# A change to a kernel

A Trainium2 kernel in raw Bass. Each change is traced through the code before it is run; then its result is given, and at the end why.

## The inputs

From the reference program:

~~~python
kernel_name = 'mk_adaln_d1_jaxref_r2_1c199f'
~~~

The reference program's inputs, by name, type and shape:

~~~text
L0_attn_x: float32 [1, 8192, 512]
L0_attn_Wq: float32 [1024, 512]
L0_attn_Wk: float32 [1024, 512]
L0_attn_Wv: float32 [1024, 512]
L0_attn_Wo: float32 [512, 1024]
L0_attn_Wg: float32 [1024, 512]
L0_attn_Wog: float32 [1024, 512]
L0_attn_Wd: float32 [16, 512]
L0_attn_bd: float32 [16]
L0_attn_norm_w: float32 [1024]
L0_ffn_W_r: float32 [512, 512]
L0_ffn_W_k: float32 [512, 512]
L0_ffn_W_v: float32 [512, 512]
L0_ffn_mu_r: float32 [512]
L0_ffn_mu_k: float32 [512]
L0_c: float32 [1, 512]
L0_wmod: float32 [512, 3072]
~~~

## The kernel

This version passes the check below. Parts that the changes do not touch are left out, as marked.

~~~python
from contextlib import ExitStack
import concourse.bass as bass
from concourse import mybir
F32 = mybir.dt.float32
F32R = mybir.dt.float32r
ALU = mybir.AluOpType
ACT = mybir.ActivationFunctionType
P = 128
DM = 512
HID = 1024
H = 16
DH = HID // H
TOK = 8192
CH = 128
NC = 2
T = NC * CH
NT = TOK // T
KD = DM // P
NP = HID // P
LN_EPS = 1e-5
RMS_EPS = 1.1920928955078125e-07
SA, CA, GA, SB, CB, GB = range(6)
def hold(eng, sem, value):
    if isinstance(value, int) and value <= 0:
        return
    eng.wait_ge(sem, value)
def signals(nc, ctx, prefix, names):
    return {n: ctx.enter_context(nc.semaphore(f"{prefix}_{n}")) for n in names.split()}
def three_passes(nc, out, w_hi, w_lo, x_hi, x_lo, first, last):
    nc.tensor.matmul(out, w_hi, x_hi, start=first, stop=False)
    nc.tensor.matmul(out, w_hi, x_lo, start=False, stop=False)
    return nc.tensor.matmul(out, w_lo, x_hi, start=False, stop=last)
def norm_parts(nc, ctx, name, sets):
    n = {"s": signals(nc, ctx, name, "x stats mv var_eps rstd xn")}
    for part, shape in (("x", [P, NC, DM]), ("stats", [P, sets, NC, 6]), ("mv", [P, sets, NC, 2]),
                        ("var_eps", [P, sets, NC]), ("rstd", [P, sets, NC])):
        n[part] = ctx.enter_context(nc.sbuf_tensor(f"{name}_norm_{part}", shape, F32))
    return n
def prepare(nc, t, jobs, name, norm=None, x_first=None, first=None):
    NS, NB = 4, 4
    is_mod = [len(job) == 2 for job in jobs]
    scales = [not m and job[1] is not None for m, job in zip(is_mod, jobs)]
    before = lambda flags, n: sum(flags[:n])
    banks_before = lambda n: 4 * (n - before(is_mod, n))
    with ExitStack() as ctx:
        stage = [ctx.enter_context(nc.sbuf_tensor(f"{name}_stage{n}", [P, 4, 512], F32)) for n in range(NS)]
        scaled = ctx.enter_context(nc.sbuf_tensor(f"{name}_scaled", [P, 4, 512], F32))
        sign = ctx.enter_context(nc.sbuf_tensor(f"{name}_sign", [P, 4, KD], F32))
        sums = ctx.enter_context(nc.sbuf_tensor(f"{name}_sums", [P, 2, 512], F32))
        bank = [ctx.enter_context(nc.psum_tensor(f"{name}_ps{n}", [P, 512], F32)) for n in range(NB)]
        mod_ps = [ctx.enter_context(nc.psum_tensor(f"{name}_mod{n}", [P, 512], F32)) for n in range(2)]
        s = signals(nc, ctx, name, "turned hi lo scaled read sum mod_out gate step "
                    "small filled masks exp one silu wd wd_hi mu")
        loaded = [ctx.enter_context(nc.semaphore(f"{name}_loaded{n}")) for n in range(NS)]
        if first:
            NV = 2 * KD + NP
            wd_rows = ctx.enter_context(nc.sbuf_tensor("wd_rows", [H, DM], F32))
            vec_rows = ctx.enter_context(nc.sbuf_tensor("vec_rows", [NV, P], F32))
            c_col = ctx.enter_context(nc.sbuf_tensor("c_col", [P, KD], F32))
            silu = ctx.enter_context(nc.sbuf_tensor("silu", [P, 3, KD], F32))
            wd_ps = ctx.enter_context(nc.psum_tensor("wd_ps", [P, 512], F32))
        block = ctx.enter_context(nc.Block())
        @block.sync
        def _(sp):
            for n, job in enumerate(jobs):
                if n >= NS:
                    m = n - NS
                    if scales[m]:
                        sp.wait_ge(s["scaled"], before(scales, m + 1))
                    else:
                        sp.wait_ge(s["read"], m + 1)
                sp.dma_start(stage[n % NS][:, :, :], job[0]).then_inc(loaded[n % NS], 16)
# ... lines 73 to 82 left out
        def _(pe):
            if first:
                pe.wait_ge(s["masks"], 1)
            for n, job in enumerate(jobs):
# ... lines 87 to 95 left out
                if scales[n]:
                    pe.wait_ge(s["scaled"], before(scales, n + 1))
                else:
                    pe.wait_ge(loaded[n % NS], 16 * (n // NS + 1))
                src = scaled if scales[n] else stage[n % NS]
                for k in range(4):
                    m = banks_before(n) + k
# ... lines 103 to 116 left out
        def bank_ready(eng, n, k):
            if k < 3:
                eng.wait_ge(s["turned"], 3 * (n - before(is_mod, n)) + k + 1)
            else:
                eng.wait_ge(s["read"], n + 1)
        @block.gpsimd
        def _(pool):
# ... lines 124 to 136 left out
            for n, job in enumerate(jobs):
                if scales[n]:
# ... lines 139 to 144 left out
                    for r in range(4):
                        last = nc.gpsimd.tensor_scalar(scaled[:, r, :], stage[n % NS][:, r, :], job[1][:, r:r + 1],
                                                       1.0, ALU.mult, ALU.mult)
                    last.then_inc(s["scaled"], 1)
        @block.scalar
        def _(act):
# ... lines 151 to 154 left out
            for n, job in enumerate(jobs):
                if is_mod[n]:
                    continue
                for k, (hi, _, col_scale) in enumerate(job[2]):
                    m = banks_before(n) + k
                    bank_ready(act, n, k)
                    if col_scale is None:
                        nc.scalar.copy(hi, bank[m % NB][:, :]).then_inc(s["hi"], 1)
                    else:
                        nc.scalar.activation(hi, bank[m % NB][:, :], ACT.Copy, scale=col_scale).then_inc(s["hi"], 1)
        @block.vector
        def _(dve):
            if first:
# ... lines 168 to 175 left out
                dve.wait_ge(s["one"], 2)
                nc.vector.tensor_tensor(t["silu_c"][:, :], c_col[:, :], silu[:, 2, :], ALU.mult).then_inc(s["silu"], 1)
            def finish_mod(n):
                v, m = jobs[n][1], before(is_mod, n)
# ... lines 180 to 184 left out
                if v in (CA, CB):
                    nc.vector.tensor_scalar(t["ca1" if v == CA else "cb1"][:, :], g, 1.0, None, ALU.add)
                if v in (GA, GB):
                    nc.vector.tensor_scalar(sign[:, 0, :], g, 0.0, 2.0, ALU.is_ge, ALU.mult)
                    nc.vector.scalar_tensor_tensor(out=sign[:, 1, :], in0=g, scalar=-1.0, in1=g, op0=ALU.mult,
                                                   op1=ALU.max).then_inc(s["step"], 1)
                    dve.wait_ge(s["step"], 2 * gates + 1)
                    nc.vector.tensor_scalar(sign[:, 2, :], sign[:, 1, :], 0.25, None, ALU.max)
                    nc.vector.tensor_scalar(sign[:, 3, :], sign[:, 0, :], -1.0, None, ALU.add).then_inc(s["step"], 1)
                    dve.wait_ge(s["step"], 2 * gates + 2)
                    nc.vector.tensor_tensor(t["ga" if v == GA else "gb"][:, :], sign[:, 2, :], sign[:, 3, :],
                                            ALU.mult).then_inc(s["gate"], 1)
                    dve.wait_ge(s["gate"], gates + 1)
            unfinished = None
            for n, job in enumerate(jobs):
# ... lines 200 to 211 left out
                if n == 4 and norm:
                    dve.wait_ge(norm["s"]["rstd"], 1)
                    for c in range(NC):
                        nc.vector.tensor_scalar(norm["x"][:, c, :], norm["x"][:, c, :], norm["mv"][:, 0, c, 0:1],
                                                norm["rstd"][:, 0, c:c + 1], ALU.subtract,
                                                ALU.mult).then_inc(norm["s"]["xn"], 1)
                if is_mod[n]:
                    m = before(is_mod, n)
                    dve.wait_ge(loaded[n % NS], 16 * (n // NS + 1))
                    for k in range(KD):
                        rows, weight = stage[n % NS][:, k, :], t["silu_c"][:, k:k + 1]
                        if k == 0:
                            if first:
                                dve.wait_ge(s["silu"], 1)
                            nc.vector.tensor_scalar(sums[:, m % 2, :], rows, weight, None, ALU.mult).then_inc(s["sum"], 1)
                        else:
                            dve.wait_ge(s["sum"], KD * m + k)
                            nc.vector.scalar_tensor_tensor(out=sums[:, m % 2, :], in0=rows, scalar=weight, in1=sums[:, m % 2, :],
                                                           op0=ALU.mult, op1=ALU.add).then_inc(s["sum"], 1)
                    if unfinished is not None:
                        finish_mod(unfinished)
                    unfinished = n
                    continue
                if unfinished is not None:
                    finish_mod(unfinished)
                    unfinished = None
                for k, (hi, lo, col_scale) in enumerate(job[2]):
                    m = banks_before(n) + k
                    dve.wait_ge(s["hi"], m + 1)
                    if col_scale is None:
                        nc.vector.tensor_tensor(lo, bank[m % NB][:, :], hi.bitcast(F32),
                                                ALU.subtract).then_inc(s["lo"], 1)
                    else:
                        nc.vector.scalar_tensor_tensor(out=lo, in0=bank[m % NB][:, :], scalar=col_scale,
                                                       in1=hi.bitcast(F32), op0=ALU.mult,
                                                       op1=ALU.subtract).then_inc(s["lo"], 1)
                if n == 1 and first:
# ... lines 249 to 257 left out
                    dve.wait_ge(s["mu"], 1)
                    nc.vector.tensor_scalar(t["one_minus_mu"][:, :, :], t["mu"][:, :, :], -1.0, 1.0, ALU.mult, ALU.add)
KINDS = "gqk"
VZ = (512 + H) // 2
USES = [(kind, b) for b in range(4) for kind in KINDS] + [("v", b) for b in range(4)]
USES += [(kind, b) for b in range(4, NP) for kind in KINDS] + [("v", 4), ("v", 5)]
BY_ACT = [u for u in USES if u[0] != "k"]
NU, NA = len(USES), len(BY_ACT)
def attention_pass(nc, t, W, norm, x_v, o_v, h_v, cum_v, cum_b):
    with ExitStack() as ctx:
        def sb(name, shape, dt=F32):
            return ctx.enter_context(nc.sbuf_tensor(name, shape, dt))
        def ps(name, shape):
            return ctx.enter_context(nc.psum_tensor(name, shape, F32))
# ... lines 272 to 278 left out
        o = sb("o", [P, 2, NC, CH])
        prob = sb("prob", [P, 2, 4, CH])
        g_raw = sb("g_raw", [P, NC * H])
        sb("q_filler", [P, 16])
# ... lines 283 to 295 left out
        psB = ps("psB", [P, 2, 4, CH])
        psS, psX, psN = psB[:, :, 0:2, :], psB[:, 0, 2:4, :], psB[0:2 * NC * H, 1, 2, :]
        psQ = ps("psQ", [P, 4, CH])
        psI, psK = psQ[:, 0:2, :], psQ[:, 2:4, :]
# ... lines 300 to 303 left out
        s = signals(nc, ctx, "a", "xT hT h_hi h_lo h_kept zb softin e1 l soft g_raw cum w_new n_turned n_out n_rows "
                 "cur proj by_act k e mask score prob kT kw inc mid state held ready gla inter o zero")
        s.update(norm["s"])
        store = [ctx.enter_context(nc.semaphore(f"a_store{n}")) for n in range(2)]
        spread = [ctx.enter_context(nc.semaphore(f"a_spread{n}")) for n in range(4)]
        grow = [ctx.enter_context(nc.semaphore(f"a_grow{n}")) for n in range(2)]
        block = ctx.enter_context(nc.Block())
        def evacuated(eng, i, u):
            if u < 0:
                i, u = i - 1, u + NU
                if isinstance(i, int) and i < 0:
                    return
            kind, b = USES[u]
            if kind == "k":
                hold(eng, s["k"], NP * i + b + 1)
            else:
                hold(eng, s["by_act"], NA * i + BY_ACT.index(USES[u]) + 1)
        def proj_done(i, use):
            return NU * i + USES.index(use) + 1
        def act_done(i, use):
            return NA * i + BY_ACT.index(use) + 1
        def spread_rows(sp, i, p):
            hold(sp, s["e"], NP * i + p - 3)
            sp.dma_start(cum_rows[:, p % 4, :, :].rearrange("p (c h) t -> p c h t", c=NC),
                         cum_b[i, 0, :, 2 * p:2 * p + 2, :].unsqueeze(0).to_broadcast([P, NC, 2, CH])
                         ).then_inc(spread[p % 4], 16)
        def grow_rows(sp, i, p):
            hold(sp, s["inter"], NP * i + p - 1)
            for h in range(2):
                sp.dma_start(grown[h * DH:(h + 1) * DH, p % 2, :, :],
                             cum_b[i, 1, :, 2 * p + h, :].unsqueeze(0).to_broadcast([DH, NC, CH])
                             ).then_inc(grow[p % 2], 16)
# ... lines 336 to 357 left out
                if p == 0 and proj:
                    sp.wait_ge(s["h_lo"], KD * (i + 1))
                    for part, h in enumerate((h_hi, h_lo)):
                        sp.dma_start(h_v[i, :, part, :, :], h[:, :, :].bitcast(F32)).then_inc(s["h_kept"], 16)
        @block.sync
        def _(sp):
            sp_tile(sp, 0, False, True, True)
            sp_tile(sp, 1, True, True, True)
            with sp.Fori(2, NT - 1) as i:
                sp_tile(sp, i, True, True, True)
            sp_tile(sp, NT - 1, True, True, False)
            sp_tile(sp, NT, True, False, False)
            for n in range(2):
                sp.wait_ge(store[n], 16 * NP // 2 * NT)
            sp.wait_ge(s["h_kept"], 32 * NT)
        def project(i, kind, b, pe):
            u = USES.index((kind, b))
            bank = psJ[u % 2]
            evacuated(pe, i, u - 2)
            for k in range(KD):
                if u == 0:
                    pe.wait_ge(s["h_lo"], KD * i + k + 1)
                if kind == "v":
                    c, at, n = (b // 2, b % 2 * VZ, VZ) if b < 4 else (b - 4, 0, 512)
                    hh, hl = (a[:, k, c * CH:(c + 1) * CH] for a in (h_hi, h_lo))
                    wh, wl = (a[:, k, at:at + n] for a in W["v0" if b < 4 else "v1"])
                    last = three_passes(nc, bank[:, 0:n], hh, hl, wh, wl, k == 0, k == KD - 1)
                else:
                    wh, wl = (a[:, k, b * P:(b + 1) * P] for a in W[kind])
                    last = three_passes(nc, bank[:, 0:T], wh, wl, h_hi[:, k, :], h_lo[:, k, :], k == 0, k == KD - 1)
            last.then_inc(s["proj"], 1)
        def turn_x(pe, n):
            pe.wait_ge(s["xn"], NC * (n + 1))
            hold(pe, s["hT"], KD * n)
            hold(pe, s["w_new"], n)
            for k in range(KD):
                for c in range(NC):
                    last = nc.tensor.transpose(psT[:, k, c * CH:(c + 1) * CH], x[:, c, k * P:(k + 1) * P],
                                               t["ident"][:, :])
                last.then_inc(s["xT"], 1)
        def weigh_v(pe, n, p):
            pe.wait_ge(s["prob"], n + 1)
            hold(pe, s["o"], n)
            for c in range(NC):
                for h in range(2):
                    last = nc.tensor.matmul(psO[h * DH:(h + 1) * DH, c, :],
                                            v[:, c, p * P + h * DH:p * P + (h + 1) * DH],
                                            prob[:, p % 2, 2 * h + c, :], start=True, stop=True,
                                            tile_position=(0, h * DH))
            last.then_inc(s["gla"], 1)
        def pe_tile(pe, i, gla, proj, prep, opens=False):
            j = i - 1
            for p in range(NP):
                n = NP * j + p
                if gla:
                    pe.wait_ge(s["k"], n + 1)
                    hold(pe, s["prob"], n)
                    if p == 7 and proj:
                        pe.wait_ge(s["n_out"], i + 1)
                    for c in range(NC):
                        last = nc.tensor.transpose(psX[:, c, :], kg[:, p, c * CH:(c + 1) * CH], t["ident"][:, :])
                    last.then_inc(s["kT"], 1)
                if p == 6 and proj:
                    pe.wait_ge(s["g_raw"], i + 1)
                    for n3, m in enumerate(("upto", "after", "ones")):
                        last = nc.tensor.matmul(psC[:, n3 * NC * H:(n3 + 1) * NC * H], t[m][:, :], g_raw[:, :],
                                                start=True, stop=True)
                    last.then_inc(s["cum"], 1)
                if p == 0 and gla:
                    project(j, "v", 4, pe)
                if p > 0 and proj:
                    project(i, "g", p - 1, pe)
                if gla:
                    if p > 0 or not opens:
                        weigh_v(pe, n - 1, (p - 1) % NP)
                    pe.wait_ge(s["kw"], n + 1)
                    hold(pe, s["inter"], n)
                    pe.wait_ge(s["by_act"], act_done(j, ("q", p)))
                    pe.wait_ge(s["by_act"], act_done(j, ("v", 5 if p > 3 else 3)))
                    for c in range(NC):
                        for h in range(2):
                            r = slice(h * DH, (h + 1) * DH)
                            last = nc.tensor.matmul(psK[r, c, r], kw[:, c, r],
                                                    v[:, c, p * P + h * DH:p * P + (h + 1) * DH],
                                                    start=True, stop=True, tile_position=(0, h * DH))
                    last.then_inc(s["inc"], 1)
                    for c in range(NC):
                        for b in range(2):
                            for h in range(2):
                                r, rows = slice(h * DH, (h + 1) * DH), slice(b * DH, (b + 1) * DH)
                                last = nc.tensor.matmul(psS[rows, h, c, :], kg[r, p, c * CH + b * DH:c * CH + (b + 1) * DH],
                                                        q[r, p, c * CH:(c + 1) * CH], start=True, stop=True,
                                                        tile_position=(h * DH, b * DH))
                    last.then_inc(s["score"], 1)
                    nc.tensor.matmul(psI[:, 0, :], state[:, p, :], q[:, p, 0:CH], start=True,
                                     stop=True).then_inc(s["held"], 1)
                if p == 0 and gla:
                    project(j, "v", 5, pe)
                if p > 0 and proj:
                    project(i, "q", p - 1, pe)
                    if p == 6:
                        pe.wait_ge(s["w_new"], i + 1)
                    project(i, "k", p - 1, pe)
                if gla:
                    pe.wait_ge(s["state"], n + 1)
                    nc.tensor.matmul(psI[:, 1, :], mid[:, :], q[:, p, CH:T], start=True,
                                     stop=True).then_inc(s["ready"], 1)
                if p == 4 and proj:
                    for b in range(4):
                        project(i, "v", b, pe)
                if p == 6 and proj:
                    nc.tensor.transpose(psN, w_new[:, 0:2, :].rearrange("p a b -> p (a b)"),
                                        t["ident"][:, :]).then_inc(s["n_turned"], 1)
                if p == 6 and prep:
                    turn_x(pe, i + 1)
            if proj:
                for kind in KINDS:
                    project(i, kind, NP - 1, pe)
        @block.tensor
        def _(pe):
            turn_x(pe, 0)
            pe_tile(pe, 0, False, True, True)
            pe_tile(pe, 1, True, True, True, True)
            with pe.Fori(2, NT - 1) as i:
                pe_tile(pe, i, True, True, True)
            pe_tile(pe, NT - 1, True, True, False)
            pe_tile(pe, NT, True, False, False)
            weigh_v(pe, NP * NT - 1, NP - 1)
        def affine_h(act, n):
            hold(act, s["h_lo"], KD * n)
            for k in range(KD):
                act.wait_ge(s["xT"], KD * n + 2 * (k // 2) + 2)
                nc.scalar.activation(hT[:, k, :], psT[:, k, :], ACT.Identity, bias=t["mod"][:, SA, k:k + 1],
                                     scale=t["ca1"][:, k:k + 1]).then_inc(s["hT"], 1)
        def round_h(act, i):
            act.wait_ge(s["hT"], KD * (i + 1))
            hold(act, s["proj"], NU * i)
            hold(act, s["h_kept"], 32 * i)
            for k in range(KD):
                nc.scalar.copy(h_hi[:, k, :], hT[:, k, :]).then_inc(s["h_hi"], 1)
        def copy_v(act, i, b):
            bank = psJ[USES.index(("v", b)) % 2]
            act.wait_ge(s["proj"], proj_done(i, ("v", b)))
            hold(act, s["gla"], NP * (i - 1) + (4 if b < 4 else 8))
            if b >= 4:
                last = nc.scalar.copy(v[:, b - 4, 512:HID], bank[:, :])
            elif b % 2 == 0:
                last = nc.scalar.copy(v[:, b // 2, 0:VZ], bank[:, 0:VZ])
            else:
                nc.scalar.copy(v[:, b // 2, VZ:512], bank[:, 0:512 - VZ])
                last = nc.scalar.copy(zt[:, 0, b // 2, :], bank[:, 512 - VZ:VZ])
            last.then_inc(s["by_act"], 1)
        def copy_g(act, i, b):
            act.wait_ge(s["proj"], proj_done(i, ("g", b)))
            hold(act, s["k"], NP * i + b - 1)
            nc.scalar.activation(gate[:, b % 2, :], psJ[USES.index(("g", b)) % 2][:, 0:T], ACT.Tanh,
                                 scale=0.5).then_inc(s["by_act"], 1)
        def softplus(act, i):
            act.wait_ge(s["softin"], i + 1)
            nc.scalar.activation(zt[:, 0, :, :], zt[:, 2, :, :], ACT.Exp).then_inc(s["e1"], 1)
            act.wait_ge(s["e1"], i + 1)
            nc.scalar.activation(zt[:, 2, :, :], zt[:, 0, :, :], ACT.Ln, bias=1.0).then_inc(s["l"], 1)
        def copy_q(act, i, b):
            act.wait_ge(s["proj"], proj_done(i, ("q", b)))
            hold(act, s["ready"], NP * (i - 1) + b + 1)
            nc.scalar.copy(q[:, b, :], psJ[USES.index(("q", b)) % 2][:, 0:T]).then_inc(s["by_act"], 1)
        def turn_decay(act, i):
            act.wait_ge(s["cum"], i + 1)
            hold(act, s["cur"], i)
            nc.scalar.activation(w_new[:, 0, :], psC[:, 0:NC * H], ACT.Copy, scale=-1.0)
            nc.scalar.activation(w_new[:, 1:4, :], psC.rearrange("p (a b) -> p a b", a=3),
                                 ACT.Exp).then_inc(s["w_new"], 1)
        def act_tile(act, i, gla, proj, prep):
            j = i - 1
            for p in range(NP):
                n = NP * j + p
                if gla:
                    act.wait_ge(s["mask"], n + 1)
                    hold(act, s["gla"], n - 1)
                    if p == 0:
                        act.wait_ge(s["cur"], i)
                    for c in range(NC):
                        for h in range(2):
                            last = nc.scalar.activation(prob[:, p % 2, 2 * h + c, :], cum_rows[:, p % 4, 2 * c + h, :], ACT.Exp,
                                                        bias=w_cur[:, 0, c, 2 * p + h:2 * p + h + 1], scale=-1.0)
                    last.then_inc(s["e"], 1)
                    if p == 6 and proj:
                        turn_decay(act, i)
                    if p == 1:
                        copy_v(act, j, 5)
                if p == 0 and gla:
                    copy_v(act, j, 4)
                if p == 0 and proj:
                    round_h(act, i)
                if p > 0 and proj:
                    copy_g(act, i, p - 1)
                    if p == 5:
                        softplus(act, i)
                    copy_q(act, i, p - 1)
                if p == 4 and proj:
                    for b in range(4):
                        copy_v(act, i, b)
                if p == 6 and proj and not gla:
                    turn_decay(act, i)
                if p == 7 and prep:
                    affine_h(act, i + 1)
            if proj:
                copy_g(act, i, NP - 1)
                copy_q(act, i, NP - 1)
        @block.scalar
        def _(act):
            affine_h(act, 0)
            act_tile(act, 0, False, True, True)
            act_tile(act, 1, True, True, True)
            with act.Fori(2, NT - 1) as i:
                act_tile(act, i, True, True, True)
            act_tile(act, NT - 1, True, True, False)
            act_tile(act, NT, True, False, False)
        def norm_stats(dve, n):
            dve.wait_ge(s["x"], 16 * (n + 1))
            for c in range(NC):
                last = nc.vector.bn_stats(stats[:, c, :], x[:, c, :])
            last.then_inc(s["stats"], 1)
            dve.wait_ge(s["stats"], n + 1)
            nc.vector.memset(tick[:, 0:1], 0.0)
            for c in range(NC):
                last = nc.vector.bn_aggr(mv[:, c, :], stats[:, c, :])
            last.then_inc(s["mv"], 1)
            dve.wait_ge(s["mv"], n + 1)
            nc.vector.tensor_scalar(var_eps[:, :], mv[:, :, 1], LN_EPS, None, ALU.add).then_inc(s["var_eps"], 1)
        def norm_x(dve, n):
            dve.wait_ge(s["rstd"], n + 1)
            for c in range(NC):
                nc.vector.tensor_scalar(x[:, c, :], x[:, c, :], mv[:, c, 0:1], rstd[:, c:c + 1], ALU.subtract,
                                        ALU.mult).then_inc(s["xn"], 1)
        def rest_h(dve, i, k):
            dve.wait_ge(s["h_hi"], KD * i + k + 1)
            nc.vector.tensor_tensor(h_lo[:, k, :], hT[:, k, :], h_hi[:, k, :].bitcast(F32),
                                    ALU.subtract).then_inc(s["h_lo"], 1)
        def gate_k(dve, i, b):
            dve.wait_ge(s["by_act"], act_done(i, ("g", b)))
            dve.wait_ge(s["proj"], proj_done(i, ("k", b)))
            hold(dve, s["ready"], NP * (i - 1) + b + 1)
            nc.vector.scalar_tensor_tensor(out=kg[:, b, :], in0=gate[:, b % 2, :], scalar=1.0,
                                           in1=psJ[USES.index(("k", b)) % 2][:, 0:T], op0=ALU.add,
                                           op1=ALU.mult).then_inc(s["k"], 1)
        def add_o(dve, n, p, j):
            dve.wait_ge(s["gla"], n + 1)
            dve.wait_ge(s["inter"], n + 1)
            hold(dve, store[p % 2], 16 * (NP // 2 * j + p // 2))
            nc.vector.tensor_tensor(o[:, p % 2, :, :], inter[:, :, :], psO[:, :, :], ALU.add).then_inc(s["o"], 1)
        def dve_tile(dve, i, gla, proj, prep, opens=False):
            j = i - 1
            for p in range(NP):
                n = NP * j + p
                if p == 5 and proj:
                    dve.wait_ge(s["by_act"], act_done(i, ("v", 3)))
                    nc.vector.tensor_tensor(zt[:, 1, :, :], zt[:, 0, :, :],
                                            t["bd"][:, :].unsqueeze(1).to_broadcast([P, NC, H]),
                                            ALU.add).then_inc(s["zb"], 1)
                    dve.wait_ge(s["zb"], i + 1)
                    nc.vector.scalar_tensor_tensor(out=zt[:, 2, :, :], in0=zt[:, 1, :, :], scalar=-1.0,
                                                   in1=zt[:, 1, :, :], op0=ALU.mult, op1=ALU.min).then_inc(s["softin"], 1)
                if gla:
                    if p == 0:
                        dve.wait_ge(s["cur"], i)
                    dve.wait_ge(s["kT"], n + 1)
                    hold(dve, s["inc"], n)
                    nc.vector.tensor_tensor(
                        kw[:, :, :].rearrange("p c (h d) -> p c h d", h=2),
                        psX.rearrange("p c (h d) -> p c h d", h=2),
                        w_cur[:, 2, :, 2 * p:2 * p + 2].unsqueeze(3).to_broadcast([P, NC, 2, DH]),
                        ALU.mult).then_inc(s["kw"], 1)
                    dve.wait_ge(s["e"], n + 1)
                    dve.wait_ge(s["score"], n + 1)
                    nc.vector.tensor_tensor(prob[:, p % 2, :, :].rearrange("p (h c) t -> p h c t", h=2),
                                            prob[:, p % 2, :, :].rearrange("p (h c) t -> p h c t", h=2), psS, ALU.mult).then_inc(s["prob"], 1)
                    if p > 0 or not opens:
                        add_o(dve, n - 1, (p - 1) % NP, j if p else j - 1)
                    dve.wait_ge(s["held"], n + 1)
                    hold(dve, s["ready"], n)
                    for h in range(2):
                        r = slice(h * DH, (h + 1) * DH)
                        last = nc.vector.scalar_tensor_tensor(
                            out=mid[r, r], in0=state[r, p, r], scalar=w_cur[r, 3, 0, 2 * p + h:2 * p + h + 1],
                            in1=psK[r, 0, r], op0=ALU.mult, op1=ALU.add)
                    last.then_inc(s["mid"], 1)
                if gla:
                    dve.wait_ge(s["mid"], n + 1)
                    for h in range(2):
                        r = slice(h * DH, (h + 1) * DH)
                        last = nc.vector.scalar_tensor_tensor(
                            out=state[r, p, r], in0=mid[r, r], scalar=w_cur[r, 3, 1, 2 * p + h:2 * p + h + 1],
                            in1=psK[r, 1, r], op0=ALU.mult, op1=ALU.add)
                    last.then_inc(s["state"], 1)
                if p == 0 and proj:
                    for k in range(2 if gla else KD):
                        rest_h(dve, i, k)
                if p == 5 and proj:
                    dve.wait_ge(s["l"], i + 1)
                    nc.vector.scalar_tensor_tensor(out=zt[:, 0, :, :], in0=zt[:, 1, :, :], scalar=0.0, in1=zt[:, 2, :, :],
                                                   op0=ALU.max, op1=ALU.add).then_inc(s["soft"], 1)
                    dve.wait_ge(s["soft"], i + 1)
                    nc.vector.tensor_scalar(g_raw[:, :], zt[:, 0, :, :].rearrange("p c h -> p (c h)"), -1.0, None,
                                            ALU.mult).then_inc(s["g_raw"], 1)
                if p == 6 and proj:
                    dve.wait_ge(s["n_turned"], i + 1)
                    hold(dve, s["n_rows"], 16 * i)
                    nc.vector.tensor_copy(cum_out[:, :], psN).then_inc(s["n_out"], 1)
                if p == 4 and prep:
                    norm_stats(dve, i + 1)
                if p == 5 and prep:
                    norm_x(dve, i + 1)
                if p > 0 and proj:
                    gate_k(dve, i, p - 1)
                if gla:
                    dve.wait_ge(s["ready"], n + 1)
                    hold(dve, s["o"], n)
                    dve.wait_ge(grow[p % 2], 32 * (NP // 2 * j + p // 2 + 1))
                    nc.vector.tensor_tensor(inter[:, :, :], grown[:, p % 2, :, :], psI[:, 0:2, :],
                                            ALU.mult).then_inc(s["inter"], 1)
                    if p == 0 and proj:
                        rest_h(dve, i, 2)
                    if p == 0 and proj:
                        rest_h(dve, i, 3)
            if proj:
                dve.wait_ge(s["w_new"], i + 1)
                hold(dve, s["state"], NP * i)
                nc.vector.tensor_copy(w_cur[:, :, :, :].rearrange("p a c h -> p (a c h)"),
                                      w_new[:, :, :].rearrange("p a b -> p (a b)")).then_inc(s["cur"], 1)
                gate_k(dve, i, NP - 1)
        @block.vector
        def _(dve):
            nc.vector.memset(state[:, :, :], 0.0)
            nc.vector.memset(mid[:, :], 0.0).then_inc(s["zero"], 1)
            dve.wait_ge(s["zero"], 1)
            dve_tile(dve, 0, False, True, True)
            dve_tile(dve, 1, True, True, True, True)
            with dve.Fori(2, NT - 1) as i:
                dve_tile(dve, i, True, True, True)
            dve_tile(dve, NT - 1, True, True, False)
            dve_tile(dve, NT, True, False, False)
            add_o(dve, NP * NT - 1, NP - 1, NT - 1)
        def rsqrt(pool, n):
            pool.wait_ge(s["var_eps"], n + 1)
            nc.gpsimd.tensor_tensor(rstd[:, :], var_eps[:, :], t["minus_half"][:, 0:NC], ALU.pow).then_inc(s["rstd"], 1)
        def mask_rows(pool, i, p, fill):
            pool.wait_ge(spread[p % 4], 16 * (NP // 4 * i + p // 4 + 1))
            hold(pool, s["mask"], NP * i + p)
            nc.gpsimd.tensor_tensor(tick[:, 1:2], t["zeros"][:, :], t["zeros"][:, :], ALU.mult)
            nc.gpsimd.affine_select(out=cum_rows[:, p % 4, :, :], in_=cum_rows[:, p % 4, :, :], compare_op=ALU.is_ge,
                                    fill=fill, base=0, pattern=[[0, 4], [1, CH]],
                                    channel_multiplier=-1).then_inc(s["mask"], 1)
        def pool_tile(pool, i, gla, proj, prep, fill):
            j = i - 1
            for p in range(NP):
                if gla:
                    mask_rows(pool, j, p, fill)
                if p == 4 and prep:
                    rsqrt(pool, i + 1)
        @block.gpsimd
        def _(pool):
            far = pool.to_reg(1.0e30)
            pool_tile(pool, 0, False, True, True, far)
            pool_tile(pool, 1, True, True, True, far)
            with pool.Fori(2, NT - 1) as i:
                pool_tile(pool, i, True, True, True, far)
            pool_tile(pool, NT - 1, True, True, False, far)
            pool_tile(pool, NT, True, False, False, far)
def output_pass(nc, t, W, x_v, o_v, h_v, out_v):
    with ExitStack() as ctx:
        def sb(name, shape, dt=F32):
            return ctx.enter_context(nc.sbuf_tensor(name, shape, dt))
        def ps(name, shape):
            return ctx.enter_context(nc.psum_tensor(name, shape, F32))
        sb("h_filler", [P, 48])
        h_hi = sb("h_hi2", [P, KD, T], F32R)
        h_lo = sb("h_lo2", [P, KD, T], F32R)
        sb("o_filler", [P, 80])
        o = sb("o_cols", [P, NP, T])
        og = sb("og", [P, 2, 2, T])
        sq = sb("sq", [P, NP, T])
        z_hi = sb("z_hi", [P, NP, T], F32R)
        z_lo = sb("z_lo", [P, NP, T], F32R)
        x1 = sb("x1", [P, NC, DM])
        x1_old = sb("x1_old", [P, NC, DM])
        x2n = sb("x2n", [P, NC, DM])
        ra_hi = sb("ra_hi", [P, KD, T], F32R)
        ra_lo = sb("ra_lo", [P, KD, T], F32R)
        sb("x_filler", [P, 80])
        xk_hi = sb("xk_hi", [P, KD, T], F32R)
        xk_lo = sb("xk_lo", [P, KD, T], F32R)
        h2 = sb("h2", [P, KD, T + 1])
        sb("b_filler", [P, 8])
        mix = sb("mix", [P, KD, T])
        prev = sb("prev", [P, KD, T])
        r = sb("r_gate", [P, NC, DM])
        relu = sb("relu", [P, 2, 2, T])
        stats = sb("stats", [P, NC, 6])
        mv = sb("mv", [P, NC, 2])
        var_eps = sb("var_eps", [P, 2, NC])
# ... lines 759 to 769 left out
        def load_h(sp, i):
            for part, h in enumerate((h_hi, h_lo)):
                sp.dma_start(h[:, :, :].bitcast(F32), h_v[i, :, part, :, :]).then_inc(s["hl"], 16)
# ... lines 773 to 788 left out
        def _(sp):
            load_h(sp, 0)
            sp.dma_start(o[:, :, :], o_v[0]).then_inc(s["ol"], 16)
            sp_tile(sp, 0, True, False, True)
            sp_tile(sp, 1, True, True, True)
            with sp.Fori(2, NT - 1) as i:
                sp_tile(sp, i, True, True, True)
            sp_tile(sp, NT - 1, True, True, False)
            sp_tile(sp, NT, False, True, False)
            sp.wait_ge(s["store"], 16 * NC * NT)
        def turn(pe, src, sem):
            for k in range(KD):
                for c in range(NC):
                    last = nc.tensor.transpose(psT[:, k, c * CH:(c + 1) * CH], src[:, c, k * P:(k + 1) * P],
                                               t["ident"][:, :])
                last.then_inc(sem, 1)
        def rows_product(bank, a_hi, a_lo, w, c, half, blocks, ready=()):
            for k in range(blocks):
                for at, eng, sem, value in ready:
                    if at == k:
                        eng.wait_ge(sem, value)
                ah, al = (a[:, k, c * CH:(c + 1) * CH] for a in (a_hi, a_lo))
                wh, wl = (a[:, k, half * 512:(half + 1) * 512] for a in w)
                last = three_passes(nc, bank[:, :], ah, al, wh, wl, k == 0, k == blocks - 1)
            return last
        def turn_x2(pe, j):
            pe.wait_ge(s["xn2"], NC * (j + 1))
            hold(pe, s["h2"], KD * j)
            turn(pe, x2n, s["xT2"])
        def pe_tile(pe, i, att, ffn, prep, behind=False):
            j = i - 1
            if ffn and not behind:
                turn_x2(pe, j)
            if att:
                pe.wait_ge(s["hl"], 32 * (i + 1))
                for n in range(4):
                    if n < 2:
                        hold(pe, s["relu"], KD * (i - 1))
                    else:
                        pe.wait_ge(s["sg"], 4 * i + n - 1)
                    for b in range(2 * n, 2 * n + 2):
# ... lines 830 to 836 left out
            if att:
# ... lines 838 to 844 left out
                for c in range(NC):
                    ready = [(2 * n, pe, s["zl"], 4 * i + n + 1) for n in range(4)]
                    rows_product(psW[c], z_hi, z_lo, W["o"], c, 0, NP, ready if c == 0 else ()).then_inc(s["wo"], 1)
            if ffn:
                pe.wait_ge(s["xr"], j + 1)
# ... lines 850 to 854 left out
            if ffn:
                pe.wait_ge(s["xk"], j + 1)
                pe.wait_ge(s["x1"], NC * (i + 1) if att else NC * i)
                hold(pe, s["relu"], KD * j)
                for n in range(KD):
# ... lines 860 to 865 left out
                for c in range(NC):
                    ready = [(k, pe, s["ka"], KD * j + k + 1) for k in range(KD)]
                    rows_product(psR[c], ra_hi, ra_lo, W["v2"], c, 0, KD, ready if c == 0 else ()).then_inc(s["kv"], 1)
        @block.tensor
        def _(pe):
            pe_tile(pe, 0, True, False, True)
            pe_tile(pe, 1, True, True, True, True)
            with pe.Fori(2, NT - 1) as i:
                pe_tile(pe, i, True, True, True)
            pe_tile(pe, NT - 1, True, True, False)
            pe_tile(pe, NT, False, True, False)
        def act_tile(act, i, att, ffn, prep):
            j = i - 1
            def copy_z(n):
                act.wait_ge(s["z"], 4 * i + n + 1)
                nc.scalar.copy(z_hi[:, 2 * n:2 * n + 2, :], o[:, 2 * n:2 * n + 2, :]).then_inc(s["zh"], 1)
# ... lines 882 to 908 left out
            if ffn:
                for n in range(KD):
                    act.wait_ge(s["kt"], KD * j + n + 1)
                    hold(act, s["ka"], KD * j + n - 1 if n else KD * j)
                    nc.scalar.activation(relu[:, n % 2, 0, :], psK[n][:, 0:T], ACT.Relu).then_inc(s["relu"], 1)
                    act.wait_ge(s["relu"], KD * j + n + 1)
                    nc.scalar.activation(relu[:, n % 2, 1, :], relu[:, n % 2, 0, :], ACT.Square).then_inc(s["k2"], 1)
        @block.scalar
        def _(act):
            act.wait_ge(s["zero"], 1)
            act_tile(act, 0, True, False, True)
            act_tile(act, 1, True, True, True)
            with act.Fori(2, NT - 1) as i:
                act_tile(act, i, True, True, True)
            act_tile(act, NT - 1, True, True, False)
            act_tile(act, NT, False, True, False)
        def row_stats(dve, n):
            for c in range(NC):
                last = nc.vector.bn_stats(stats[:, c, :], x1[:, c, :])
            last.then_inc(s["st2"], 1)
            dve.wait_ge(s["st2"], n + 1)
            nc.vector.memset(tick[:, 0:1], 0.0)
            for c in range(NC):
                last = nc.vector.bn_aggr(mv[:, c, :], stats[:, c, :])
            last.then_inc(s["mv2"], 1)
            dve.wait_ge(s["mv2"], n + 1)
            nc.vector.tensor_scalar(var_eps[:, 0, :], mv[:, :, 1], LN_EPS, None, ALU.add).then_inc(s["ve2"], 1)
        def norm_second(dve, n):
            dve.wait_ge(s["rstd2"], n + 1)
            hold(dve, s["xT2"], KD * n)
            for c in range(NC):
                nc.vector.tensor_scalar(x2n[:, c, :], x1[:, c, :], mv[:, c, 0:1], rstd[:, 0, c:c + 1],
                                        ALU.subtract, ALU.mult).then_inc(s["xn2"], 1)
        def shift_mix(dve, j, m, hi, lo, s_prev, s_mix, s_hi, s_lo):
            for k in range(KD):
                last = nc.vector.tensor_scalar(prev[:, k, :], h2[:, k, 0:T], t["one_minus_mu"][:, m, k:k + 1], None,
                                               ALU.mult)
            last.then_inc(s_prev, 1)
            dve.wait_ge(s_prev, j + 1)
            for k in range(KD):
                last = nc.vector.scalar_tensor_tensor(out=mix[:, k, :], in0=h2[:, k, 1:T + 1],
                                                      scalar=t["mu"][:, m, k:k + 1], in1=prev[:, k, :],
                                                      op0=ALU.mult, op1=ALU.add)
            last.then_inc(s_mix, 1)
            dve.wait_ge(s_mix, j + 1)
# ... lines 954 to 956 left out
        def rest_z(dve, i, n):
            dve.wait_ge(s["zh"], 4 * i + n + 1)
            nc.vector.tensor_tensor(z_lo[:, 2 * n:2 * n + 2, :], o[:, 2 * n:2 * n + 2, :],
                                    z_hi[:, 2 * n:2 * n + 2, :].bitcast(F32), ALU.subtract).then_inc(s["zl"], 1)
        def dve_tile(dve, i, att, ffn, prep):
            j = i - 1
            if att:
                dve.wait_ge(s["sq"], 2 * (i + 1))
                for n in range(4):
                    cols = o[:, 2 * n:2 * n + 2, :]
                    dve.wait_ge(s["sg"], 4 * i + n + 1)
                    nc.vector.tensor_tensor(cols, cols, og[:, n % 2, :, :], ALU.mult).then_inc(s["z"], 1)
                    if n > 0:
                        rest_z(dve, i, n - 1)
                rest_z(dve, i, 3)
                dve.wait_ge(s["ss"], i + 1)
                nc.vector.tensor_scalar(var_eps[:, 1, :], psR[0][:, 0:NC], 1.0 / HID, RMS_EPS, ALU.mult,
                                        ALU.add).then_inc(s["ve3"], 1)
            if ffn:
# ... lines 976 to 983 left out
            if att:
                dve.wait_ge(s["rstd3"], i + 1)
                dve.wait_ge(s["xb"], 16 * (i + 1))
                for c in range(NC):
                    dve.wait_ge(s["wo"], NC * i + c + 1)
                    nc.vector.scalar_tensor_tensor(out=x1[:, c, :], in0=psW[c][:, :], scalar=rstd[:, 1, c:c + 1],
                                                   in1=x1[:, c, :], op0=ALU.mult, op1=ALU.add).then_inc(s["x1"], 1)
                dve.wait_ge(s["x1"], NC * (i + 1))
                row_stats(dve, i)
# ... lines 993 to 1002 left out
            if ffn:
                for c in range(NC):
                    dve.wait_ge(s["kv"], NC * j + c + 1)
                    nc.vector.tensor_tensor(r[:, c, :], psR[c][:, :], r[:, c, :], ALU.mult).then_inc(s["fin1"], 1)
                    dve.wait_ge(s["fin1"], NC * j + c + 1)
                    nc.vector.tensor_tensor(r[:, c, :], x1_old[:, c, :], r[:, c, :], ALU.add).then_inc(s["fin"], 1)
# ... lines 1009 to 1012 left out
        def _(dve):
            nc.vector.memset(h2[:, :, 0:1], 0.0).then_inc(s["zero"], 1)
            dve.wait_ge(s["zero"], 1)
            nc.vector.memset(tick[:, 0:1], 0.0).then_inc(s["last"], 1)
            dve_tile(dve, 0, True, False, True)
            dve_tile(dve, 1, True, True, True)
            with dve.Fori(2, NT - 1) as i:
                dve_tile(dve, i, True, True, True)
            dve_tile(dve, NT - 1, True, True, False)
            dve_tile(dve, NT, False, True, False)
        def rsqrt(pool, which, n, ready, done):
            pool.wait_ge(ready, n + 1)
            nc.gpsimd.tensor_tensor(rstd[:, which, :], var_eps[:, which, :], t["minus_half"][:, 0:NC],
                                    ALU.pow).then_inc(done, 1)
        def pool_tile(pool, i, att, ffn, prep):
            if att:
                pool.wait_ge(s["sq"], 2 * (i + 1))
                nc.gpsimd.tensor_tensor(sq[:, 0:4, :], sq[:, 0:4, :], sq[:, 4:8, :], ALU.add).then_inc(s["sum4"], 1)
                pool.wait_ge(s["sum4"], i + 1)
                nc.gpsimd.tensor_tensor(sq[:, 0:2, :], sq[:, 0:2, :], sq[:, 2:4, :], ALU.add).then_inc(s["sum2"], 1)
                pool.wait_ge(s["sum2"], i + 1)
                nc.gpsimd.tensor_tensor(sq[:, 0, :], sq[:, 0, :], sq[:, 1, :], ALU.add).then_inc(s["sum1"], 1)
                rsqrt(pool, 1, i, s["ve3"], s["rstd3"])
                rsqrt(pool, 0, i, s["ve2"], s["rstd2"])
        @block.gpsimd
        def _(pool):
            pool_tile(pool, 0, True, False, True)
            pool_tile(pool, 1, True, True, True)
            with pool.Fori(2, NT - 1) as i:
                pool_tile(pool, i, True, True, True)
            pool_tile(pool, NT - 1, True, True, False)
def adaln_gla_block(nc, x, wq, wk, wv, wo, wg, wog, wd, bd, norm_w, w_r, w_k, w_v, mu_r, mu_k, c, wmod, out):
    o_dram = nc.dram_tensor("o_dram", (NT, P, NP, T), F32).ap()
    x_v = x.rearrange("a (i c p) d -> (a i) p c d", c=NC, p=CH)
    out_v = out.rearrange("a (i c p) d -> (a i) p c d", c=NC, p=CH)
    cum_dram = nc.dram_tensor("cum_dram", (NT, 2 * NC * H, CH), F32).ap()
    cum_v = cum_dram
    cum_b = cum_dram.rearrange("i (a c h) t -> i a c h t", a=2, c=NC)
    h_dram = nc.dram_tensor("h_dram", (NT, P, 2, KD * T), F32).ap()
    h_v = h_dram.rearrange("i p a (k t) -> i p a k t", k=KD)
    o_v = o_dram.rearrange("i p b (c t) -> i p b c t", c=NC)
    with ExitStack() as ctx:
# ... lines 1055 to 1062 left out
        ):
            t[name] = ctx.enter_context(nc.sbuf_tensor(f"c_{name}", shape, dt))
        small = {"c": c, "wd": wd, "bd": bd, "mu_r": mu_r, "mu_k": mu_k, "norm_w": norm_w}
        wmod_v = wmod.rearrange("(p t) (v n) -> v p t n", t=KD, v=6)
        def pair(ctx2, name, blocks, width):
            return [ctx2.enter_context(nc.sbuf_tensor(f"w_{name}_{part}", [P, blocks, width], F32R))
                    for part in ("hi", "lo")]
        def rows(w, n):
            return w.rearrange("(n r p) d -> n p r d", r=4, p=P)[n]
        with ExitStack() as first:
            W = {name: pair(first, name, KD, HID) for name in "qgk"}
            W["v0"] = pair(first, "v0", KD, 512 + H)
            norm = norm_parts(nc, first, "an", 1)
            first.enter_context(nc.sbuf_tensor("a_filler", [P, 8], F32))
# ... lines 1077 to 1079 left out
            for name, w in (("q", wq), ("g", wg), ("k", wk), ("v", wv)):
                for n in range(2):
                    half = t["half"][:, 0:1] if name == "k" else None
                    into, at = (W[f"v{n}"], 0) if name == "v" else (W[name], n * 512)
                    cols = [(*(a[:, k, at:at + 512] for a in into), half) for k in range(KD)]
                    jobs.append((rows(w, n), None, cols))
# ... lines 1086 to 1089 left out
        with ExitStack() as second:
            W = {"og": pair(second, "og", KD, HID), "o": pair(second, "o", NP, DM)}
# ... lines 1092 to 1106 left out
_INS = ["L0_attn_x", "L0_attn_Wq", "L0_attn_Wk", "L0_attn_Wv", "L0_attn_Wo", "L0_attn_Wg", "L0_attn_Wog", "L0_attn_Wd",
        "L0_attn_bd", "L0_attn_norm_w", "L0_ffn_W_r", "L0_ffn_W_k", "L0_ffn_W_v", "L0_ffn_mu_r", "L0_ffn_mu_k", "L0_c",
        "L0_wmod"]
def kernel(**inputs):
# ... lines 1111 to 1116 left out
    for name in _INS:
        a = _np.ascontiguousarray(inputs[name])
        arrays[f"in_{name}_dram"] = a
        args.append(nc.dram_tensor(f"in_{name}_dram", a.shape, _mybir.dt.from_np(a.dtype), kind="ExternalInput").ap())
    out = nc.dram_tensor("out_0_dram", (1, TOK, DM), _mybir.dt.float32, kind="ExternalOutput").ap()
# ... lines 1122 to 1125 left out
~~~

## The check

Each version is built for the chip and then run in the instruction-level simulator with its race detector on. The run must end, and the outputs must be finite and agree with the reference within bounds. A version can fail by a data race, a semaphore race, a deadlock, NaN or inf, wrong values, a read of memory that it has not written, or a refusal by the build. The simulator fills memory that was never written with NaN and refuses most reads of bytes that still belong to an earlier tile. The race detector takes semaphore waits and drains, with what follows from them, as order. Queue order serves between TensorE's matmuls and transposes, except in the row-tile case below; on another engine it does not order a compute instruction's write after an earlier compute instruction's read, whatever the distance. It also counts as data races, when nothing orders them, two engines on one PSUM bank and 32-partition quadrant, reads included; two matmuls from different row tiles of one tiling mode into one bank and quadrant; and two Pool instructions in which different Q7 cores both read or both write the same 16 partitions, the cores being counted from each operand's start partition. A wait on an engine's compute instruction covers its earlier compute instructions. Most reads of SBUF or PSUM bytes last written under another tensor's name are refused, padding included.

## Change 1, to the kernel above

~~~diff
--- before.py
+++ after.py
@@ -460,6 +460,8 @@
                     project(i, "k", p - 1, pe)
                 if gla:
                     pe.wait_ge(s["state"], n + 1)
+                    if p == 6 and proj:
+                        pe.wait_ge(s["prob"], n + 1)
                     nc.tensor.matmul(psI[:, 1, :], mid[:, :], q[:, p, CH:T], start=True,
                                      stop=True).then_inc(s["ready"], 1)
                 if p == 4 and proj:
@@ -628,12 +630,6 @@
                         psX.rearrange("p c (h d) -> p c h d", h=2),
                         w_cur[:, 2, :, 2 * p:2 * p + 2].unsqueeze(3).to_broadcast([P, NC, 2, DH]),
                         ALU.mult).then_inc(s["kw"], 1)
-                    dve.wait_ge(s["e"], n + 1)
-                    dve.wait_ge(s["score"], n + 1)
-                    nc.vector.tensor_tensor(prob[:, p % 2, :, :].rearrange("p (h c) t -> p h c t", h=2),
-                                            prob[:, p % 2, :, :].rearrange("p (h c) t -> p h c t", h=2), psS, ALU.mult).then_inc(s["prob"], 1)
-                    if p > 0 or not opens:
-                        add_o(dve, n - 1, (p - 1) % NP, j if p else j - 1)
                     dve.wait_ge(s["held"], n + 1)
                     hold(dve, s["ready"], n)
                     for h in range(2):
@@ -650,6 +646,12 @@
                             out=state[r, p, r], in0=mid[r, r], scalar=w_cur[r, 3, 1, 2 * p + h:2 * p + h + 1],
                             in1=psK[r, 1, r], op0=ALU.mult, op1=ALU.add)
                     last.then_inc(s["state"], 1)
+                    dve.wait_ge(s["e"], n + 1)
+                    dve.wait_ge(s["score"], n + 1)
+                    nc.vector.tensor_tensor(prob[:, p % 2, :, :].rearrange("p (h c) t -> p h c t", h=2),
+                                            prob[:, p % 2, :, :].rearrange("p (h c) t -> p h c t", h=2), psS, ALU.mult).then_inc(s["prob"], 1)
+                    if p > 0 or not opens:
+                        add_o(dve, n - 1, (p - 1) % NP, j if p else j - 1)
                 if p == 0 and proj:
                     for k in range(2 if gla else KD):
                         rest_h(dve, i, k)
~~~

### Trace

1. The hunks.
 a. `pe_tile`: at `p == 6 and proj`, under `gla`, a new `pe.wait_ge(s["prob"], n + 1)` stands between the `state` wait and the `psI[:, 1, :]` matmul.
 b. `dve_tile`: the waits on `e` and `score`, the in-place multiply into `prob` that reads `psS`, and `add_o(n - 1)` leave their place after `kw`. With `add_o` go its waits on `gla`, `inter` and `store`.
 c. The same lines return after the `state` increment, before `rest_h`. Shapes, slots and indices are unchanged.

2. PSUM layout. `psB` is two 2 KiB banks. `psS` occupies columns 0:2 of both, `psX` is in bank 0, `psN` in bank 1. `psQ` is one bank holding `psI` and `psK`. The Trainium skill states that two engines on one bank and quadrant collide, even at disjoint columns.

3. Can PE write `psB` while DVE reads `psS` later than before? PE writes it at three places.
 - The `psX` transpose of the next head has `hold(pe, s["prob"], n)`. For n=1 that is prob >= 1, so multiply 0 is done; from p=7 to the next p=0 the same count runs on.
 - The `psS` matmuls follow that transpose and `kw`.
 - The `psN` transpose at p=6 used to be covered by `state` n+1, which followed prob. Now `state` says nothing of prob.
 Take i=1, p=6: n=6. PE waits state >= 7, then prob >= 7, then issues ready and the `psN` transpose. The added wait covers multiply 6. At i=0 there is no `gla`, so no `psS` read; at i=NT `proj` is false, so no `psN`.

4. Is bank `psQ` still ordered, now that `mid` comes sooner? DVE waits `held` n+1; that increment is on the matmul after all `psK` and `psS` matmuls of the head. PE's next write to `psQ` waits `state` n+1, after both `psK` reads. The following `psK` write has `hold(pe, s["inter"], n)`, after the `psI` read. Closed.

5. Which waits did `mid` and `state` lose in front of them?
 - `score` n+1: implied by `held`, later on PE.
 - `e` n+1: concerns `prob` and `cum_rows`, which `mid` does not touch.
 - `gla` n and `inter` n: concern `psO` and `inter`.
 - `store`: concerns `o`.
 The write of `mid` after DVE's own earlier read needs more than queue order: `hold(dve, s["ready"], n)` gives it, since the n-th ready follows PE's wait on state n. `state` follows the wait on `mid` n+1, so its write is ordered after `mid`'s read of the same block.

6. `w_cur` is rewritten at the tile's end under `hold(dve, s["state"], NP * i)`. Does ACT's bias read still precede it? The p=7 multiply waits e >= NP*i earlier on DVE. DVE's own readers are `kw`, `mid` and `state`, all covered by state NP*i; the moved multiply does not read `w_cur`.

7. `prob`, `inter`, `psO`. ACT writes `prob[:, p % 2]`, and the multiply still waits `e`. ACT's reuse two heads on waits gla n-1, behind weigh_v(n-2). `add_o(n - 1)` still waits inter n, and the write of `inter` for n follows with `hold(dve, s["o"], n)`. PE's weigh_v(n) has `hold(pe, s["o"], n)`. Any bank shared with `psO` or `psC` is declared in lines left out.

8. Can the new wait close a cycle? At i=1, p=6, PE needs prob 7. DVE needs held 7 and ready 6 (both issued by PE already), mid, state, then e 7 and score 7. ACT's e 7 needs mask 7 and gla 5, issued earlier, and ACT's p=5 copies, whose projections PE issued at p=5. PE already waits `w_new` i+1 before the k projection, and `turn_decay` sits after that exponential on ACT, so e 7 precedes this point anyway. DVE's `n_turned` wait comes after the multiply, so it does not block it.

9. Other heads: PE at p+1 needs prob n+1 for its transpose; DVE reaches that multiply after state n+1, fed by `held`, which PE issues without needing prob n+1. `add_o(n - 1)` waits gla n, issued before `held`. At i=1, p=0, `opens` skips `add_o` and ready 0 is no hold. The closing weigh_v waits prob NP*NT, met at the last head. SP's stores sit in `sp_tile`, partly left out; `add_o` waits for the same store counts and now no longer delays `state`.

10. At p=5 the gate block still follows `add_o` on DVE, so `g_raw` covers the same reads as before. No increment was added or dropped, so every semaphore count stands, and arithmetic is identical.

11. Weighing. The riskiest access is the `psN` transpose into bank 1 beside the later `psS` read; `pe.wait_ge(s["prob"], n + 1)` closes it. No fault followed from the printed lines. The forecast is a pass, with doubt left for the unseen PSUM declarations and store lines.

Verdict before the run: it passes the check (chance of passing: 92 in 100).

### Result

The version passed the check. It also gave the right result on a Trainium2 chip.

## Why change 1 passed

A near version failed with a data race:

~~~text
PsumBankConflict: PSUM bank conflict (core 0): PE WRITE(psB) and the earlier DVE READ(psB) both use PSUM bank 1, partitions 0-31, and nothing orders them: the earlier instruction is DVE instruction #164 and engine PE is only synchronized with DVE instructions through #163.
Prior Instruction I-4504 : DVE TensorTensor wait:S[a_score]>=7 out=[dt.float32@prob_set:[[1024, 128], [1, 512]]] in=[dt.float32@prob_set:[[1024, 128], [1, 512]], dt.float32@psB_set:[[1024, 128], [512, 2], [1, 256]]] op=AluOpType.mult  update:S[a_prob]++1
[cut]
~~~

From that version to this one:

~~~diff
--- before.py
+++ after.py
@@ -461,4 +461,6 @@
                 if gla:
                     pe.wait_ge(s["state"], n + 1)
+                    if p == 6 and proj:
+                        pe.wait_ge(s["prob"], n + 1)
                     nc.tensor.matmul(psI[:, 1, :], mid[:, :], q[:, p, CH:T], start=True,
                                      stop=True).then_inc(s["ready"], 1)
@@ -646,5 +648,4 @@
                     last.then_inc(s["state"], 1)
                     dve.wait_ge(s["e"], n + 1)
-                    dve.wait_ge(s["score"], n + 1)
                     dve.wait_ge(s["score"], n + 1)
                     nc.vector.tensor_tensor(prob[:, p % 2, :, :].rearrange("p (h c) t -> p h c t", h=2),
~~~

The move puts DVE's read of `psS` after the `state` increment. `psS` covers columns 0:2 of both `psB` banks, and `psN` is `psB[0:2 * NC * H, 1, 2, :]`, in bank 1. The Trainium skill says two engines on one bank and quadrant collide even at different columns, and the check counts reads too.

The other PE writes to `psB` stay ordered. The `psX` transpose has `hold(pe, s["prob"], n)`, and the next `psS` matmuls come behind it and behind `kw`. The `psN` transpose at p=6 had only `state` n+1, which formerly followed `prob` n+1 on DVE and no longer does. The added `pe.wait_ge(s["prob"], n + 1)` restores that order.

The near version lacks this wait. Its message names bank 1 and a DVE multiply with `wait:S[a_score]>=7`, so n=6, that is i=1, p=6. PE is synchronized only through #163, likely the `state` write just before the multiply, #164. The PE instruction is not printed; the code leaves the `psN` transpose, because by p=7 the `psX` hold already asks for prob >= 7.

The new wait closes no cycle: `held` 7 and `ready` 6 are already issued, and `w_new` already puts `e` 7 before it.

The trace in hindsight. Step 3 decided it: it found the `psN` transpose at n=6, saw that `state` no longer covers the multiply, and matched the added wait of 7. That is the near version's conflict.

Step 9 has one false phrase: `add_o` "now no longer delays `state`". That holds for head n's own increment, n+1; `add_o(n - 1)` still stands ahead of head n+1's `state`, count n+2, on DVE. The conclusion is untouched.

Steps 7, 9 and 11 left doubts on unprinted PSUM declarations and `sp_tile` stores; the pass settles these for the simulator, and the chip run gave the right result. Step 8's freedom from a cycle is borne out.

To carry over. When an engine's PSUM read is moved behind a semaphore increment that another engine used as proof of that read, list every later access by another engine to the same bank and quadrant, at other columns too, and check that something still orders each after the moved read, such as a wait on its own semaphore or on a later compute instruction of the reading engine.
